# A change to a kernel

A Trainium2 kernel in Tile for eight cores. Each change is traced through the code before it is run; then its result is given, and at the end why.

## The inputs

From the reference program:

~~~python
kernel_name = 'mk_flamingo_gated_d1_seqx_r8_243b42'
~~~

The reference program's inputs, by name, type and shape, before any split over the cores:

~~~text
x: bfloat16 [8, 128, 512]
ctx_4096: bfloat16 [8, 128, 512]
g_xattn: bfloat16 [1]
g_ffn: bfloat16 [1]
L0_xattn_Wq: bfloat16 [512, 512]
L0_xattn_bq: bfloat16 [512]
L0_xattn_Wk: bfloat16 [512, 128]
L0_xattn_bk: bfloat16 [128]
L0_xattn_Wv: bfloat16 [512, 128]
L0_xattn_bv: bfloat16 [128]
L0_xattn_Wo: bfloat16 [512, 512]
L0_xattn_bo: bfloat16 [512]
L0_ffn_w1: bfloat16 [1792, 512]
L0_ffn_w1_scale: bfloat16 [14, 4]
L0_ffn_w3: bfloat16 [1792, 512]
L0_ffn_w3_scale: bfloat16 [14, 4]
L0_ffn_w2: bfloat16 [512, 1792]
L0_ffn_w2_scale: bfloat16 [4, 14]
~~~

## The kernel

This version passes the check below.

~~~python
import concourse.bass as bass
import concourse.tile as tile
from concourse import mybir
from concourse.libnrt import PhysicalAddress, get_dma_mask_from_physical, logical_to_physical_core_id
BF = mybir.dt.bfloat16
F32 = mybir.dt.float32
ACT = mybir.ActivationFunctionType
ALU = mybir.AluOpType
AX = mybir.AxisListType
GROUPS = [list(range(8))]
CORES = ("core_a", "core_b", "hbm")
QUAD = ("core_a", "core_b")
def input_shard_spec():
    return {
        "x": (CORES, None, None),
        "ctx_4096": (CORES, None, None),
        "L0_ffn_w1": ("hbm", QUAD),
        "L0_ffn_w1_scale": ("hbm", QUAD),
        "L0_ffn_w3": ("hbm", QUAD),
        "L0_ffn_w3_scale": ("hbm", QUAD),
        "L0_ffn_w2": (QUAD, "hbm"),
        "L0_ffn_w2_scale": (QUAD, "hbm"),
    }
def peers(arm):
    node = arm.node_id_4 & 1
    base = arm.logical - arm.logical % 8
    at = [PhysicalAddress.from_phys(logical_to_physical_core_id(base + r, node, trn_type="TRN2")) for r in range(8)]
    return arm.logical % 8, at
def die_masks(me, at):
    near = [r for r in range(8) if get_dma_mask_from_physical(me.phys, at[r].phys) == 0xFFFF]
    far = [r for r in range(8) if r not in near]
    far_mask = get_dma_mask_from_physical(me.phys, at[far[0]].phys)
    return near, 0xFFFF & ~far_mask, far, far_mask
def norm_stats(nc, pool, src, eps, name):
    st = pool.tile([128, 6], F32, name=name + "_st")
    mv = pool.tile([128, 2], F32, name=name + "_mv")
    ln = pool.tile([128, 1], F32, name=name + "_ln")
    rs = pool.tile([128, 1], F32, name=name + "_rs")
    nc.vector.bn_stats(out=st[:], in_=src)
    nc.vector.bn_aggr(out=mv[:], in_=st[:])
    nc.scalar.activation(ln[:], mv[:, 1:2], ACT.Ln, bias=eps)
    nc.scalar.activation(rs[:], ln[:], ACT.Exp, scale=-0.5)
    return mv[:, 0:1], rs[:]
def kernel(tc, ins, outs):
    nc = tc.nc
    out = outs[0]
    P = 128
    w1, w3, w2 = ins["L0_ffn_w1"], ins["L0_ffn_w3"], ins["L0_ffn_w2"]
    with (
        tc.sbuf_pool(name="sb", bufs=1) as sb,
        tc.psum_pool(name="ps", bufs=1) as ps,
        tc.manual_schedule(),
    ):
        def sbt(name, shape, dtype=BF, **kw):
            return sb.tile(shape, dtype, name=name, **kw)
        def pst(name, shape, tag, dtype=F32):
            return ps.tile(shape, dtype, name=name, tag=tag, bufs=1 if tag in "YM" else 2)
        x, cx = sbt("x", [P, 512]), sbt("cx", [P, 512])
        wk, wv = sbt("wk", [P, 4, 128]), sbt("wv", [P, 4, 128])
        wq = [sbt(f"wq{i}", [P, 2, 512]) for i in range(2)]
        wo = [sbt(f"wo{g}", [P, 512]) for g in range(4)]
        raw = [sbt(f"raw{k}", [P, 7, 128]) for k in range(3)]
        sc1, sc3, sc2 = sbt("sc1", [P, 7]), sbt("sc3", [P, 7]), sbt("sc2", [P, 7])
        sc2f = sbt("sc2f", [P, 7], F32)
        bq, bk, bv, bo = sbt("bq", [1, 512]), sbt("bk", [1, 128]), sbt("bv", [1, 128]), sbt("bo", [1, 512])
        bot = sbt("bot", [1, 512])
        gg, tg = sbt("gg", [P, 2]), sbt("tg", [P, 2], F32)
        wqr = ins["L0_xattn_Wq"][:, :].rearrange("(t p) n -> p t n", t=4)
        wor = ins["L0_xattn_Wo"][:, :].rearrange("(h g d) n -> g h d n", h=8, g=4)
        def spread(name):
            return ins[name][:, :].rearrange("a b -> (a b)").partition_broadcast(P)
        nc.scalar.preload_act_table_set("natural_log_exp_and_others")
        nc.sync.dma_start(out=x[:], in_=ins["x"][0, :, :])
        nc.scalar.dma_start(out=cx[:], in_=ins["ctx_4096"][0, :, :])
        nc.sync.dma_start(out=wk[:], in_=ins["L0_xattn_Wk"][:, :].rearrange("(p t) n -> p t n", t=4))
        nc.scalar.dma_start(out=wq[0][:], in_=wqr[:, 0:2, :])
        nc.sync.dma_start(out=wq[1][:], in_=wqr[:, 2:4, :])
        nc.sync.dma_start(out=raw[2][:], in_=w2[:, :].rearrange("p (j i) -> p j i", i=128))
        nc.scalar.dma_start(out=wv[:], in_=ins["L0_xattn_Wv"][:, :].rearrange("(p t) n -> p t n", t=4))
        nc.sync.dma_start(out=raw[0][:], in_=w1[:, :].rearrange("(j p) d -> p j d", p=P))
        nc.scalar.dma_start(out=raw[1][:], in_=w3[:, :].rearrange("(j p) d -> p j d", p=P))
        nc.sync.dma_start(out=sc2[:], in_=spread("L0_ffn_w2_scale"))
        nc.sync.dma_start(out=sc1[:], in_=spread("L0_ffn_w1_scale"))
        nc.sync.dma_start(out=sc3[:], in_=spread("L0_ffn_w3_scale"))
        for g in range(4):
            nc.sync.dma_start(out=wo[g][:], in_=wor[g])
        nc.sync.dma_start(out=bo[:], in_=ins["L0_xattn_bo"][:].unsqueeze(0))
        zero = sbt("zero", [P, 512])
        ident, nident = sbt("ident", [P, P]), sbt("nident", [P, P])
        ones, m8 = sbt("ones", [1, P]), sbt("m8", [P, 8])
        eps = sbt("eps", [P, 1], F32)
        v = sbt("v", [P, 8, 17])
        nc.vector.memset(ident[:], 0.0)
        nc.vector.memset(zero[:], 0.0)
        nc.vector.memset(m8[:], 1.0)
        nc.vector.memset(nident[:], 0.0)
        nc.vector.memset(ones[:], 1.0)
        nc.vector.memset(eps[:], 1e-5)
        nc.vector.memset(v[:], 1.0)
        nc.gpsimd.affine_select(out=ident[:], in_=ident[:], compare_op=ALU.not_equal, fill=1.0, base=0, pattern=[[-1, P]], channel_multiplier=1)
        nc.gpsimd.dma_start(out=bk[:], in_=ins["L0_xattn_bk"][:].unsqueeze(0))
        nc.gpsimd.dma_start(out=bq[:].rearrange("o (g h d) -> o g h d", g=4, h=8), in_=ins["L0_xattn_bq"][:].unsqueeze(0).rearrange("o (h g d) -> o g h d", h=8, g=4))
        nc.gpsimd.affine_select(out=m8[:], in_=m8[:], compare_op=ALU.is_ge, fill=0.0, base=0, pattern=[[-16, 8]], channel_multiplier=1)
        nc.gpsimd.affine_select(out=m8[:], in_=m8[:], compare_op=ALU.is_ge, fill=0.0, base=15, pattern=[[16, 8]], channel_multiplier=-1)
        nc.gpsimd.affine_select(out=nident[:], in_=nident[:], compare_op=ALU.not_equal, fill=-1.0, base=0, pattern=[[-1, P]], channel_multiplier=1)
        nc.gpsimd.dma_start(out=gg[:, 0:1], in_=ins["g_xattn"][:].partition_broadcast(P))
        nc.gpsimd.dma_start(out=gg[:, 1:2], in_=ins["g_ffn"][:].partition_broadcast(P))
        nc.gpsimd.dma_start(out=bv[:], in_=ins["L0_xattn_bv"][:].unsqueeze(0))
        d_ps = pst("d_ps", [P, 512], "W")
        def keep_warm(n, cols=512, into=d_ps):
            for _ in range(n):
                nc.tensor.matmul(into[:, 0:cols], zero[:, 0:128], zero[:, 0:cols], start=True, stop=True)
        keep_warm(5)
        mean, rstd = norm_stats(nc, sb, x[:], eps[:], "ln1")
        ct_ps, ct = pst("ct_ps", [P, 4, 128], "S", BF), sbt("ct", [P, 4, 128])
        cols = cx[:].rearrange("q (p t) -> q t p", t=4)
        for t in range(4):
            nc.tensor.transpose(ct_ps[:, t, :], cols[:, t, :], ident[:])
        nc.vector.tensor_copy(ct[:], ct_ps[:])
        keep_warm(2)
        k_ps = pst("k_ps", [P, 128], "T")
        for t in range(4):
            nc.tensor.matmul(k_ps[:], wk[:, t, :], ct[:, t, :], start=t == 0, stop=False)
        nc.tensor.matmul(k_ps[:], bk[:], ones[:], start=False, stop=True)
        wqp = [sbt(f"wqp{t}", [P, 4, 8, 16]) for t in range(4)]
        def permute(copy, t):
            copy(wqp[t][:], wq[t // 2][:, t % 2, :].rearrange("p (h g d) -> p g h d", h=8, g=4))
        permute(nc.scalar.copy, 0)
        xn = [sbt(f"xn{c}", [P, 256]) for c in range(2)]
        xt_ps, xt = pst("xt_ps", [P, 4, 128], "M", BF), [sbt(f"xt{c}", [P, 2, 128]) for c in range(2)]
        for c in range(2):
            nc.vector.tensor_scalar(xn[c][:], x[:, 256 * c : 256 * c + 256], mean, rstd, ALU.subtract, ALU.mult)
            for t in range(2):
                nc.tensor.transpose(xt_ps[:, 2 * c + t, :], xn[c][:, 128 * t : 128 * t + 128], ident[:])
            nc.scalar.copy(xt[c][:], xt_ps[:, 2 * c : 2 * c + 2, :])
        keep_warm(2, 256)
        permute(nc.vector.tensor_copy, 1)
        km = [sbt(f"km{u}", [P, 4, 128]) for u in range(2)]
        def masked(u):
            nc.vector.tensor_tensor(km[u][:], k_ps[:].unsqueeze(1).to_broadcast([P, 4, 128]), m8[:, 4 * u : 4 * u + 4].unsqueeze(2).to_broadcast([P, 4, 128]), ALU.mult)
        masked(0)
        permute(nc.vector.tensor_copy, 2)
        permute(nc.vector.tensor_copy, 3)
        masked(1)
        q_ps = pst("q_ps", [P, 4, 128], "W")
        qt = [sbt(f"qt{g}", [P, 128]) for g in range(4)]
        def query(g):
            for t in range(4):
                nc.tensor.matmul(q_ps[:, g, :], wqp[t][:, g].rearrange("p h d -> p (h d)"), xt[t // 2][:, t % 2, :], start=t == 0, stop=False)
            nc.tensor.matmul(q_ps[:, g, :], bq[:, 128 * g : 128 * g + 128], ones[:], start=False, stop=True)
            nc.scalar.copy(qt[g][:], q_ps[:, g, :])
        s_ps, t_ps, pts, y_pss = {}, {}, {}, {}
        yt = [sbt(f"yt{g}", [P, 128]) for g in range(4)]
        def scores(i):
            s_ps[i] = pst("s_ps", [P, 4, 128], "S")
            nc.tensor.matmul(s_ps[i][:], qt[i // 2][:], km[i % 2][:], start=True, stop=True)
        def row_max(i):
            mx = sbt("mx", [P, 4], bufs=3)
            nc.vector.tensor_reduce(out=mx[:], in_=s_ps[i][:], axis=AX.X, op=ALU.max)
            return mx
        def probs(i, mx):
            g, u = divmod(i, 2)
            t_ps[i] = pst("t_ps", [P, 4, 128], "T")
            for h in range(4):
                nc.tensor.matmul(t_ps[i][:, h, :], km[u][:, h, :], qt[g][:], start=True, stop=False)
                nc.tensor.matmul(t_ps[i][:, h, :], mx[:, h : h + 1].to_broadcast([P, 128]), nident[:], start=False, stop=True)
            pts[i] = sbt("pt", [P, 4, 128], bufs=3)
            nc.scalar.activation(pts[i][:], t_ps[i][:], ACT.Exp, scale=0.25)
        def values(i):
            g, u = divmod(i, 2)
            if u == 0:
                y_pss[g] = pst("y_ps", [P, 8, 17], "Y")
            for h in range(4):
                nc.tensor.matmul(y_pss[g][:, 4 * u + h, :], pts[i][:, h, :], v[:, 4 * u + h, :], start=True, stop=True)
        def normalize(g):
            rc = sbt("rc", [P, 8], F32, bufs=2)
            nc.vector.reciprocal(rc[:], y_pss[g][:, :, 16])
            y = sbt("y", [P, 8, 16], bufs=2)
            nc.vector.tensor_tensor(y[:], y_pss[g][:, :, 0:16], rc[:].unsqueeze(2).to_broadcast([P, 8, 16]), ALU.mult)
            return y
        def flip(g, y):
            yt_ps = pst("yt_ps", [P, 128], "M", BF)
            nc.tensor.transpose(yt_ps[:], y[:].rearrange("p h d -> p (h d)"), ident[:])
            nc.scalar.activation(yt[g][:], yt_ps[:], ACT.Copy, scale=tg[:, 0:1])
        mine = [sbt("mineA", [P, 2, 4, 128]), sbt("mineB", [P, 2, 3, 128]), sbt("mineC", [P, 7, 128])]
        full = [sbt("fullA", [P, 8, 2, 4, 128]), sbt("fullB", [P, 8, 2, 3, 128]), sbt("fullC", [P, 8, 7, 128])]
        scaled = {}
        def prescale(k, part):
            js = slice(0, 4) if part == 0 else slice(4, 7)
            n = js.stop - js.start
            scaled[k, part] = sbt(f"scaled{k}{part}", [P, n, 128])
            nc.gpsimd.tensor_tensor(scaled[k, part][:], raw[k][:, js, :], (sc1, sc3)[k][:, js].unsqueeze(2).to_broadcast([P, n, 128]), ALU.mult)
        def flip_w2():
            tp = pst("w_ps", [P, 7, 128], "W", BF)
            for j in range(7):
                nc.tensor.transpose(tp[:, j, :], raw[2][:, j, :], ident[:])
            nc.vector.tensor_tensor(mine[2][:, 0:4], tp[:, 0:4], sc2[:, 0:4].unsqueeze(2).to_broadcast([P, 4, 128]), ALU.mult)
            for j in range(4, 7):
                nc.scalar.activation(mine[2][:, j], tp[:, j], ACT.Copy, scale=sc2f[:, j : j + 1])
        def flip_w13(part):
            n = 4 - part
            tp = pst("w_ps", [P, 2, n, 128], "W", BF)
            for k in range(2):
                for j in range(n):
                    src = scaled[k, part][:, j] if (k, part) in scaled else raw[k][:, 4 * part + j]
                    nc.tensor.transpose(tp[:, k, j, :], src, ident[:])
            nc.scalar.copy(mine[part][:, 0], tp[:, 0])
            if part == 0:
                nc.vector.tensor_tensor(mine[0][:, 1], tp[:, 1], sc3[:, 0:4].unsqueeze(2).to_broadcast([P, 4, 128]), ALU.mult)
            else:
                nc.vector.tensor_copy(mine[1][:, 1], tp[:, 1])
        o_ps = None
        with tc.collective(replica_groups=GROUPS, shared_outs=[f[:] for f in full], sems=3) as cc:
            query(0)
            query(1)
            scores(0)
            nc.scalar.activation(tg[:], gg[:], ACT.Exp, scale=2.0)
            v_ps = pst("v_ps", [P, 128], "T")
            for t in range(4):
                nc.tensor.matmul(v_ps[:], ct[:, t, :], wv[:, t, :], start=t == 0, stop=False)
            nc.tensor.matmul(v_ps[:], ones[:], bv[:], start=False, stop=True)
            scores(1)
            mx = row_max(0)
            nc.vector.tensor_scalar(tg[:], tg[:], 1.0, None, ALU.add)
            nc.vector.reciprocal(tg[:], tg[:])
            nc.vector.tensor_scalar(tg[:], tg[:], -2.0, 1.0, ALU.mult, ALU.add)
            nc.vector.tensor_copy(sc2f[:], sc2[:])
            query(2)
            query(3)
            for i in range(8):
                probs(i, mx)
                if i + 1 < 8:
                    mx = row_max(i + 1)
                if i + 2 < 8:
                    scores(i + 2)
                if i == 0:
                    nc.vector.tensor_copy(v[:, :, 0:16], v_ps[:].rearrange("p (h d) -> p h d", h=8))
                    flip_w2()
                    prescale(0, 0)
                    for arm in tc.SwitchCoreId([mybir.EngineType.Pool], n=256):
                        rank, at = peers(arm)
                        near, near_mask, far, far_mask = die_masks(at[rank], at)
                        cc.remote_dma_fused([
                            bass.RemoteDMATransfer(
                                dma_engine_mask=mask, src=mine[2][:],
                                dsts=[bass.Dst(full[2][:, rank], rid=at[r].rid, pnc=at[r].pnc, write_sem=cc.sems[2].sem) for r in side])
                            for side, mask in ((near, near_mask), (far, far_mask))])
                if i > 0:
                    values(i - 1)
                if i >= 2 and i % 2 == 0:
                    y = normalize(i // 2 - 1)
                if i >= 3 and i % 2 == 1:
                    flip(i // 2 - 1, y)
                if i == 3:
                    prescale(0, 1)
                    flip_w13(0)
                    na = cc.remote_dma_broadcast_einops(full[0][:], mine[0][:], remote_sem=cc.sems[0], repeat="R p k j c -> S p R k j c")
                    prescale(1, 1)
                if i == 5:
                    flip_w13(1)
                    nb = cc.remote_dma_broadcast_einops(full[1][:], mine[1][:], remote_sem=cc.sems[1], repeat="R p k j c -> S p R k j c")
                    nc.gpsimd.tensor_scalar(bot[:], bo[:], tg[0:1, 0:1], None, ALU.mult)
                if i == 6:
                    o_ps = pst("o_ps", [P, 512], "W")
                    nc.tensor.matmul(o_ps[:], ident[:], x[:], start=True, stop=False)
                    nc.tensor.matmul(o_ps[:], ones[:], bot[:], start=False, stop=False)
                    for g in range(2):
                        nc.tensor.matmul(o_ps[:], yt[g][:], wo[g][:], start=False, stop=False)
            values(7)
            y = normalize(3)
            nc.tensor.matmul(o_ps[:], yt[2][:], wo[2][:], start=False, stop=False)
            flip(3, y)
            nc.tensor.matmul(o_ps[:], yt[3][:], wo[3][:], start=False, stop=True)
            cc.wait_inc(cc.sems[0], na, acquire=[full[0][:]])
            cc.wait_inc(cc.sems[1], nb, acquire=[full[1][:]])
            cc.wait_inc(cc.sems[2], 64, acquire=[full[2][:]])
        mean, rstd = norm_stats(nc, sb, o_ps[:], eps[:], "ln2")
        keep_warm(7, into=pst("d2_ps", [P, 512], "Y"))
        x2 = [sbt(f"x2{c}", [P, 256]) for c in range(2)]
        x2t_ps, x2t = pst("x2t_ps", [P, 4, 128], "M", BF), [sbt(f"x2t{c}", [P, 2, 128]) for c in range(2)]
        for c in range(2):
            nc.vector.tensor_scalar(x2[c][:], o_ps[:, 256 * c : 256 * c + 256], mean, rstd, ALU.subtract, ALU.mult)
        for c in range(2):
            for t in range(2):
                nc.tensor.transpose(x2t_ps[:, 2 * c + t, :], x2[c][:, 128 * t : 128 * t + 128], ident[:])
            (nc.scalar.copy if c == 0 else nc.vector.tensor_copy)(x2t[c][:], x2t_ps[:, 2 * c : 2 * c + 2, :])
        x1 = sbt("x1", [P, 512], F32)
        nc.scalar.copy(x1[:], o_ps[:])
        ht = [sbt(f"ht{j}", [P, 2, 128]) for j in range(7)]
        for j in range(7):
            f_ps = pst("f_ps", [P, 2, 2, 128], "S" if j % 2 else "T")
            part, jj = (0, j) if j < 4 else (1, j - 4)
            for k in range(2):
                for m in range(2):
                    for t in range(4):
                        nc.tensor.matmul(f_ps[:, k, m, :], full[part][:, 2 * t + m, k, jj, :], x2t[t // 2][:, t % 2, :], start=t == 0, stop=t == 3)
            sg = sbt("sg", [P, 2, 128], bufs=2)
            nc.scalar.activation(sg[:], f_ps[:, 0], ACT.Silu)
            nc.vector.tensor_tensor(ht[j][:], sg[:], f_ps[:, 1], ALU.mult)
        yo = [sbt(f"yo{c}", [P, 256]) for c in range(2)]
        every = [sbt(f"every{c}", [P, 8, 256]) for c in range(2)]
        for c in range(2):
            fo = pst("fo", [P, 2, 128], "W")
            for j in range(7):
                for m in range(2):
                    nc.tensor.matmul(fo[:], ht[j][:, m, :], full[2][:, 4 * c + m : 4 * c + 4 : 2, j, :], start=j == 0 and m == 0, stop=j == 6 and m == 1)
            nc.vector.scalar_tensor_tensor(out=yo[c][:], in0=fo[:].rearrange("p a b -> p (a b)"), scalar=tg[:, 1:2], in1=x1[:, 256 * c : 256 * c + 256], op0=ALU.mult, op1=ALU.add)
        with tc.collective(replica_groups=GROUPS, shared_outs=[e[:] for e in every], sems=2) as cc:
            n = [cc.remote_dma_broadcast_einops(every[c][:], yo[c][:], remote_sem=cc.sems[c], repeat="R p f -> S p R f") for c in range(2)]
            for c in range(2):
                cc.wait_inc(cc.sems[c], n[c], acquire=[every[c][:]])
        for c in range(2):
            nc.sync.dma_start(out=out[:, :, 256 * c : 256 * c + 256].rearrange("b s d -> s b d"), in_=every[c][:])
~~~

## The check

Each version is built for the chip and then run in the instruction-level simulator with its race detector on. The run must end, and the outputs must be finite and agree with the reference within bounds. A version can fail by a data race, a semaphore race, a deadlock, NaN or inf, wrong values, a read of memory that it has not written, or a refusal by the build. The simulator fills memory that was never written with NaN and refuses most reads of bytes that still belong to an earlier tile. Tile gives a tile its slot at its first write; tiles of one tag take their slots in the order in which the code first writes them, while other ready work may be reordered; a deadlock over slots is found when the kernel is built.

## Change 1, to the kernel above

~~~diff
--- before.py
+++ after.py
@@ -54,42 +54,42 @@
         def sbt(name, shape, dtype=BF, **kw):
             return sb.tile(shape, dtype, name=name, **kw)
         def pst(name, shape, tag, dtype=F32):
-            return ps.tile(shape, dtype, name=name, tag=tag, bufs=1 if tag in "YM" else 2)
+            return ps.tile(shape, dtype, name=name, tag=tag, bufs=2 if tag in "ST" else 1)
         x, cx = sbt("x", [P, 512]), sbt("cx", [P, 512])
         wk, wv = sbt("wk", [P, 4, 128]), sbt("wv", [P, 4, 128])
         wq = [sbt(f"wq{i}", [P, 2, 512]) for i in range(2)]
         wo = [sbt(f"wo{g}", [P, 512]) for g in range(4)]
         raw = [sbt(f"raw{k}", [P, 7, 128]) for k in range(3)]
-        sc1, sc3, sc2 = sbt("sc1", [P, 7]), sbt("sc3", [P, 7]), sbt("sc2", [P, 7])
-        sc2f = sbt("sc2f", [P, 7], F32)
+        sc = [sbt(f"sc{k}", [P, 7]) for k in range(3)]
         bq, bk, bv, bo = sbt("bq", [1, 512]), sbt("bk", [1, 128]), sbt("bv", [1, 128]), sbt("bo", [1, 512])
-        bot = sbt("bot", [1, 512])
         gg, tg = sbt("gg", [P, 2]), sbt("tg", [P, 2], F32)
         wqr = ins["L0_xattn_Wq"][:, :].rearrange("(t p) n -> p t n", t=4)
         wor = ins["L0_xattn_Wo"][:, :].rearrange("(h g d) n -> g h d n", h=8, g=4)
-        def spread(name):
-            return ins[name][:, :].rearrange("a b -> (a b)").partition_broadcast(P)
+        def load_scale(k):
+            name = f"L0_ffn_w{(1, 3, 2)[k]}_scale"
+            nc.gpsimd.dma_start(out=sc[k][:], in_=ins[name][:, :].rearrange("a b -> (a b)").partition_broadcast(P))
         nc.scalar.preload_act_table_set("natural_log_exp_and_others")
         nc.sync.dma_start(out=x[:], in_=ins["x"][0, :, :])
         nc.scalar.dma_start(out=cx[:], in_=ins["ctx_4096"][0, :, :])
         nc.sync.dma_start(out=wk[:], in_=ins["L0_xattn_Wk"][:, :].rearrange("(p t) n -> p t n", t=4))
         nc.scalar.dma_start(out=wq[0][:], in_=wqr[:, 0:2, :])
         nc.sync.dma_start(out=wq[1][:], in_=wqr[:, 2:4, :])
+        nc.scalar.dma_start(out=wv[:], in_=ins["L0_xattn_Wv"][:, :].rearrange("(p t) n -> p t n", t=4))
         nc.sync.dma_start(out=raw[2][:], in_=w2[:, :].rearrange("p (j i) -> p j i", i=128))
-        nc.scalar.dma_start(out=wv[:], in_=ins["L0_xattn_Wv"][:, :].rearrange("(p t) n -> p t n", t=4))
-        nc.sync.dma_start(out=raw[0][:], in_=w1[:, :].rearrange("(j p) d -> p j d", p=P))
-        nc.scalar.dma_start(out=raw[1][:], in_=w3[:, :].rearrange("(j p) d -> p j d", p=P))
-        nc.sync.dma_start(out=sc2[:], in_=spread("L0_ffn_w2_scale"))
-        nc.sync.dma_start(out=sc1[:], in_=spread("L0_ffn_w1_scale"))
-        nc.sync.dma_start(out=sc3[:], in_=spread("L0_ffn_w3_scale"))
+        nc.sync.dma_start(out=raw[1][:], in_=w3[:, :].rearrange("(j p) d -> p j d", p=P))
+        nc.scalar.dma_start(out=raw[0][:], in_=w1[:, :].rearrange("(j p) d -> p j d", p=P))
         for g in range(4):
             nc.sync.dma_start(out=wo[g][:], in_=wor[g])
         nc.sync.dma_start(out=bo[:], in_=ins["L0_xattn_bo"][:].unsqueeze(0))
         zero = sbt("zero", [P, 512])
         ident, nident = sbt("ident", [P, P]), sbt("nident", [P, P])
-        ones, m8 = sbt("ones", [1, P]), sbt("m8", [P, 8])
+        ones, onest, m8 = sbt("ones", [1, P]), sbt("onest", [1, P]), sbt("m8", [P, 8])
         eps = sbt("eps", [P, 1], F32)
         v = sbt("v", [P, 8, 17])
+        km = [sbt(f"km{u}", [P, 4, 128]) for u in range(2)]
+        qa = [[sbt(f"qa{u}{c}", [P, 2, 128]) for c in range(2)] for u in range(2)]
+        mxe = [[sbt(f"mxe{u}{c}", [P, 128]) for c in range(2)] for u in range(2)]
+        half = [slice(0, 64), slice(64, 128)]
         nc.vector.memset(ident[:], 0.0)
         nc.vector.memset(zero[:], 0.0)
         nc.vector.memset(m8[:], 1.0)
@@ -98,15 +98,26 @@
         nc.vector.memset(eps[:], 1e-5)
         nc.vector.memset(v[:], 1.0)
         nc.gpsimd.affine_select(out=ident[:], in_=ident[:], compare_op=ALU.not_equal, fill=1.0, base=0, pattern=[[-1, P]], channel_multiplier=1)
+        for u in range(2):
+            nc.vector.tensor_copy(km[u][half[1 - u]], ident[half[1 - u], 64 * (1 - u) : 64 * (1 - u) + 4].unsqueeze(2).to_broadcast([64, 4, 128]))
         nc.gpsimd.dma_start(out=bk[:], in_=ins["L0_xattn_bk"][:].unsqueeze(0))
         nc.gpsimd.dma_start(out=bq[:].rearrange("o (g h d) -> o g h d", g=4, h=8), in_=ins["L0_xattn_bq"][:].unsqueeze(0).rearrange("o (h g d) -> o g h d", h=8, g=4))
+        load_scale(2)
         nc.gpsimd.affine_select(out=m8[:], in_=m8[:], compare_op=ALU.is_ge, fill=0.0, base=0, pattern=[[-16, 8]], channel_multiplier=1)
+        load_scale(0)
         nc.gpsimd.affine_select(out=m8[:], in_=m8[:], compare_op=ALU.is_ge, fill=0.0, base=15, pattern=[[16, 8]], channel_multiplier=-1)
+        load_scale(1)
         nc.gpsimd.affine_select(out=nident[:], in_=nident[:], compare_op=ALU.not_equal, fill=-1.0, base=0, pattern=[[-1, P]], channel_multiplier=1)
         nc.gpsimd.dma_start(out=gg[:, 0:1], in_=ins["g_xattn"][:].partition_broadcast(P))
+        for c in range(2):
+            for u in range(2):
+                nc.gpsimd.memset(qa[u][c][half[1 - u]], 0.0)
         nc.gpsimd.dma_start(out=gg[:, 1:2], in_=ins["g_ffn"][:].partition_broadcast(P))
         nc.gpsimd.dma_start(out=bv[:], in_=ins["L0_xattn_bv"][:].unsqueeze(0))
-        d_ps = pst("d_ps", [P, 512], "W")
+        for c in range(2):
+            for u in range(2):
+                nc.gpsimd.memset(mxe[u][c][:], 0.0)
+        d_ps = pst("d_ps", [P, 512], "X")
         def keep_warm(n, cols=512, into=d_ps):
             for _ in range(n):
                 nc.tensor.matmul(into[:, 0:cols], zero[:, 0:128], zero[:, 0:cols], start=True, stop=True)
@@ -116,8 +127,8 @@
         cols = cx[:].rearrange("q (p t) -> q t p", t=4)
         for t in range(4):
             nc.tensor.transpose(ct_ps[:, t, :], cols[:, t, :], ident[:])
+        keep_warm(1)
         nc.vector.tensor_copy(ct[:], ct_ps[:])
-        keep_warm(2)
         k_ps = pst("k_ps", [P, 128], "T")
         for t in range(4):
             nc.tensor.matmul(k_ps[:], wk[:, t, :], ct[:, t, :], start=t == 0, stop=False)
@@ -127,45 +138,53 @@
             copy(wqp[t][:], wq[t // 2][:, t % 2, :].rearrange("p (h g d) -> p g h d", h=8, g=4))
         permute(nc.scalar.copy, 0)
         xn = [sbt(f"xn{c}", [P, 256]) for c in range(2)]
-        xt_ps, xt = pst("xt_ps", [P, 4, 128], "M", BF), [sbt(f"xt{c}", [P, 2, 128]) for c in range(2)]
+        xt = [sbt(f"xt{c}", [P, 2, 128]) for c in range(2)]
         for c in range(2):
             nc.vector.tensor_scalar(xn[c][:], x[:, 256 * c : 256 * c + 256], mean, rstd, ALU.subtract, ALU.mult)
+            xt_ps = pst("xt_ps", [P, 2, 128], "MS"[c], BF)
             for t in range(2):
-                nc.tensor.transpose(xt_ps[:, 2 * c + t, :], xn[c][:, 128 * t : 128 * t + 128], ident[:])
-            nc.scalar.copy(xt[c][:], xt_ps[:, 2 * c : 2 * c + 2, :])
-        keep_warm(2, 256)
+                nc.tensor.transpose(xt_ps[:, t, :], xn[c][:, 128 * t : 128 * t + 128], ident[:])
+            nc.scalar.copy(xt[c][:], xt_ps[:])
         permute(nc.vector.tensor_copy, 1)
-        km = [sbt(f"km{u}", [P, 4, 128]) for u in range(2)]
         def masked(u):
-            nc.vector.tensor_tensor(km[u][:], k_ps[:].unsqueeze(1).to_broadcast([P, 4, 128]), m8[:, 4 * u : 4 * u + 4].unsqueeze(2).to_broadcast([P, 4, 128]), ALU.mult)
+            r = half[u]
+            nc.vector.tensor_tensor(km[u][r], k_ps[r].unsqueeze(1).to_broadcast([64, 4, 128]), m8[r, 4 * u : 4 * u + 4].unsqueeze(2).to_broadcast([64, 4, 128]), ALU.mult)
         masked(0)
         permute(nc.vector.tensor_copy, 2)
         permute(nc.vector.tensor_copy, 3)
-        masked(1)
-        q_ps = pst("q_ps", [P, 4, 128], "W")
-        qt = [sbt(f"qt{g}", [P, 128]) for g in range(4)]
-        def query(g):
-            for t in range(4):
-                nc.tensor.matmul(q_ps[:, g, :], wqp[t][:, g].rearrange("p h d -> p (h d)"), xt[t // 2][:, t % 2, :], start=t == 0, stop=False)
-            nc.tensor.matmul(q_ps[:, g, :], bq[:, 128 * g : 128 * g + 128], ones[:], start=False, stop=True)
-            nc.scalar.copy(qt[g][:], q_ps[:, g, :])
-        s_ps, t_ps, pts, y_pss = {}, {}, {}, {}
+        keep_warm(2)
+        def query(c):
+            q_ps = pst("q_ps", [P, 2, 128], "YW"[c])
+            for b in range(2):
+                g = 2 * c + b
+                for t in range(4):
+                    nc.tensor.matmul(q_ps[:, b, :], wqp[t][:, g].rearrange("p h d -> p (h d)"), xt[t // 2][:, t % 2, :], start=t == 0, stop=False)
+                nc.tensor.matmul(q_ps[:, b, :], bq[:, 128 * g : 128 * g + 128], ones[:], start=False, stop=True)
+            nc.scalar.copy(qa[0][c][half[0]], q_ps[half[0]])
+            nc.scalar.copy(qa[1][c][half[1]], q_ps[half[1]])
+        s_ps, pts, y_pss, ys = {}, {}, {}, {}
         yt = [sbt(f"yt{g}", [P, 128]) for g in range(4)]
+        def q_of(i):
+            return qa[i % 2][i // 4][:, (i // 2) % 2, :]
         def scores(i):
             s_ps[i] = pst("s_ps", [P, 4, 128], "S")
-            nc.tensor.matmul(s_ps[i][:], qt[i // 2][:], km[i % 2][:], start=True, stop=True)
+            nc.tensor.matmul(s_ps[i][:], q_of(i), km[i % 2][:], start=True, stop=True)
+        def mx_of(i):
+            return mxe[i % 2][(i // 2) % 2]
         def row_max(i):
-            mx = sbt("mx", [P, 4], bufs=3)
-            nc.vector.tensor_reduce(out=mx[:], in_=s_ps[i][:], axis=AX.X, op=ALU.max)
-            return mx
-        def probs(i, mx):
-            g, u = divmod(i, 2)
-            t_ps[i] = pst("t_ps", [P, 4, 128], "T")
+            c = 64 * (1 - i % 2)
+            nc.vector.tensor_reduce(out=mx_of(i)[:, c : c + 4], in_=s_ps[i][:], axis=AX.X, op=ALU.max)
+        def add_max(i):
+            c = 64 * (1 - i % 2)
+            m_ps = pst("m_ps", [P, 128], "X")
+            nc.tensor.matmul(m_ps[:], mx_of(i)[:], nident[:], start=True, stop=True)
+            nc.scalar.copy(q_of(i)[c : c + 4], m_ps[c : c + 4])
+        def probs(i):
+            t_ps = pst("t_ps", [P, 4, 128], "T")
             for h in range(4):
-                nc.tensor.matmul(t_ps[i][:, h, :], km[u][:, h, :], qt[g][:], start=True, stop=False)
-                nc.tensor.matmul(t_ps[i][:, h, :], mx[:, h : h + 1].to_broadcast([P, 128]), nident[:], start=False, stop=True)
+                nc.tensor.matmul(t_ps[:, h, :], km[i % 2][:, h, :], q_of(i), start=True, stop=True)
             pts[i] = sbt("pt", [P, 4, 128], bufs=3)
-            nc.scalar.activation(pts[i][:], t_ps[i][:], ACT.Exp, scale=0.25)
+            nc.scalar.activation(pts[i][:], t_ps[:], ACT.Exp, scale=0.25)
         def values(i):
             g, u = divmod(i, 2)
             if u == 0:
@@ -175,68 +194,74 @@
         def normalize(g):
             rc = sbt("rc", [P, 8], F32, bufs=2)
             nc.vector.reciprocal(rc[:], y_pss[g][:, :, 16])
-            y = sbt("y", [P, 8, 16], bufs=2)
-            nc.vector.tensor_tensor(y[:], y_pss[g][:, :, 0:16], rc[:].unsqueeze(2).to_broadcast([P, 8, 16]), ALU.mult)
-            return y
-        def flip(g, y):
+            ys[g] = sbt("y", [P, 8, 16], bufs=2)
+            nc.vector.tensor_tensor(ys[g][:], y_pss[g][:, :, 0:16], rc[:].unsqueeze(2).to_broadcast([P, 8, 16]), ALU.mult)
+        def flip(g):
             yt_ps = pst("yt_ps", [P, 128], "M", BF)
-            nc.tensor.transpose(yt_ps[:], y[:].rearrange("p h d -> p (h d)"), ident[:])
+            nc.tensor.transpose(yt_ps[:], ys[g][:].rearrange("p h d -> p (h d)"), ident[:])
             nc.scalar.activation(yt[g][:], yt_ps[:], ACT.Copy, scale=tg[:, 0:1])
         mine = [sbt("mineA", [P, 2, 4, 128]), sbt("mineB", [P, 2, 3, 128]), sbt("mineC", [P, 7, 128])]
         full = [sbt("fullA", [P, 8, 2, 4, 128]), sbt("fullB", [P, 8, 2, 3, 128]), sbt("fullC", [P, 8, 7, 128])]
         scaled = {}
-        def prescale(k, part):
-            js = slice(0, 4) if part == 0 else slice(4, 7)
+        def prescale(k, js):
             n = js.stop - js.start
-            scaled[k, part] = sbt(f"scaled{k}{part}", [P, n, 128])
-            nc.gpsimd.tensor_tensor(scaled[k, part][:], raw[k][:, js, :], (sc1, sc3)[k][:, js].unsqueeze(2).to_broadcast([P, n, 128]), ALU.mult)
+            tile = sbt(f"scaled{k}_{js.start}", [P, n, 128])
+            for j in range(n):
+                scaled[k, js.start + j] = tile[:, j]
+            nc.gpsimd.tensor_tensor(tile[:], raw[k][:, js, :], sc[k][:, js].unsqueeze(2).to_broadcast([P, n, 128]), ALU.mult)
         def flip_w2():
             tp = pst("w_ps", [P, 7, 128], "W", BF)
             for j in range(7):
-                nc.tensor.transpose(tp[:, j, :], raw[2][:, j, :], ident[:])
-            nc.vector.tensor_tensor(mine[2][:, 0:4], tp[:, 0:4], sc2[:, 0:4].unsqueeze(2).to_broadcast([P, 4, 128]), ALU.mult)
-            for j in range(4, 7):
-                nc.scalar.activation(mine[2][:, j], tp[:, j], ACT.Copy, scale=sc2f[:, j : j + 1])
+                nc.tensor.transpose(tp[:, j, :], scaled[2, j], ident[:])
+            nc.scalar.copy(mine[2][:], tp[:])
         def flip_w13(part):
-            n = 4 - part
+            js = slice(0, 4) if part == 0 else slice(4, 7)
+            n = js.stop - js.start
             tp = pst("w_ps", [P, 2, n, 128], "W", BF)
-            for k in range(2):
-                for j in range(n):
-                    src = scaled[k, part][:, j] if (k, part) in scaled else raw[k][:, 4 * part + j]
-                    nc.tensor.transpose(tp[:, k, j, :], src, ident[:])
+            for j in range(n):
+                nc.tensor.transpose(tp[:, 1, j, :], raw[1][:, js.start + j], ident[:])
+            for j in range(n):
+                nc.tensor.transpose(tp[:, 0, j, :], scaled[0, js.start + j], ident[:])
+            nc.vector.tensor_tensor(mine[part][:, 1], tp[:, 1], sc[1][:, js].unsqueeze(2).to_broadcast([P, n, 128]), ALU.mult)
             nc.scalar.copy(mine[part][:, 0], tp[:, 0])
-            if part == 0:
-                nc.vector.tensor_tensor(mine[0][:, 1], tp[:, 1], sc3[:, 0:4].unsqueeze(2).to_broadcast([P, 4, 128]), ALU.mult)
-            else:
-                nc.vector.tensor_copy(mine[1][:, 1], tp[:, 1])
-        o_ps = None
-        with tc.collective(replica_groups=GROUPS, shared_outs=[f[:] for f in full], sems=3) as cc:
+        with tc.collective(replica_groups=GROUPS, shared_outs=[f[:] for f in full], sems=4) as cc:
+            prescale(2, slice(0, 7))
+            prescale(0, slice(0, 4))
             query(0)
+            scores(0)
+            masked(1)
+            row_max(0)
             query(1)
-            scores(0)
-            nc.scalar.activation(tg[:], gg[:], ACT.Exp, scale=2.0)
+            scores(1)
             v_ps = pst("v_ps", [P, 128], "T")
             for t in range(4):
                 nc.tensor.matmul(v_ps[:], ct[:, t, :], wv[:, t, :], start=t == 0, stop=False)
             nc.tensor.matmul(v_ps[:], ones[:], bv[:], start=False, stop=True)
-            scores(1)
-            mx = row_max(0)
-            nc.vector.tensor_scalar(tg[:], tg[:], 1.0, None, ALU.add)
-            nc.vector.reciprocal(tg[:], tg[:])
-            nc.vector.tensor_scalar(tg[:], tg[:], -2.0, 1.0, ALU.mult, ALU.add)
-            nc.vector.tensor_copy(sc2f[:], sc2[:])
-            query(2)
-            query(3)
-            for i in range(8):
-                probs(i, mx)
-                if i + 1 < 8:
-                    mx = row_max(i + 1)
+            for i in range(10):
+                if i < 8:
+                    add_max(i)
                 if i + 2 < 8:
                     scores(i + 2)
+                if 1 <= i <= 8:
+                    probs(i - 1)
+                if i + 1 < 8:
+                    row_max(i + 1)
                 if i == 0:
                     nc.vector.tensor_copy(v[:, :, 0:16], v_ps[:].rearrange("p (h d) -> p h d", h=8))
+                if i == 1:
+                    nc.scalar.activation(tg[:], gg[:], ACT.Exp, scale=2.0)
+                    nc.vector.tensor_scalar(tg[:], tg[:], 1.0, None, ALU.add)
+                    nc.vector.reciprocal(tg[:], tg[:])
+                    nc.vector.tensor_scalar(tg[:], tg[:], -2.0, 1.0, ALU.mult, ALU.add)
+                    nc.vector.tensor_scalar(onest[:], ones[:], tg[0:1, 0:1], None, ALU.mult)
+                if i >= 2:
+                    values(i - 2)
+                if i >= 3 and i % 2 == 1:
+                    normalize((i - 3) // 2)
+                if i >= 4 and i % 2 == 0:
+                    flip((i - 4) // 2)
+                if i == 2:
                     flip_w2()
-                    prescale(0, 0)
                     for arm in tc.SwitchCoreId([mybir.EngineType.Pool], n=256):
                         rank, at = peers(arm)
                         near, near_mask, far, far_mask = die_masks(at[rank], at)
@@ -244,48 +269,41 @@
                             bass.RemoteDMATransfer(
                                 dma_engine_mask=mask, src=mine[2][:],
                                 dsts=[bass.Dst(full[2][:, rank], rid=at[r].rid, pnc=at[r].pnc, write_sem=cc.sems[2].sem) for r in side])
-                            for side, mask in ((near, near_mask), (far, far_mask))])
-                if i > 0:
-                    values(i - 1)
-                if i >= 2 and i % 2 == 0:
-                    y = normalize(i // 2 - 1)
-                if i >= 3 and i % 2 == 1:
-                    flip(i // 2 - 1, y)
-                if i == 3:
-                    prescale(0, 1)
+                            for side, mask in ((near, near_mask), (far, far_mask))], local_sem=cc.sems[3])
+                    prescale(0, slice(4, 7))
+                if i == 4:
                     flip_w13(0)
                     na = cc.remote_dma_broadcast_einops(full[0][:], mine[0][:], remote_sem=cc.sems[0], repeat="R p k j c -> S p R k j c")
-                    prescale(1, 1)
                 if i == 5:
                     flip_w13(1)
                     nb = cc.remote_dma_broadcast_einops(full[1][:], mine[1][:], remote_sem=cc.sems[1], repeat="R p k j c -> S p R k j c")
-                    nc.gpsimd.tensor_scalar(bot[:], bo[:], tg[0:1, 0:1], None, ALU.mult)
-                if i == 6:
+                if i == 7:
                     o_ps = pst("o_ps", [P, 512], "W")
                     nc.tensor.matmul(o_ps[:], ident[:], x[:], start=True, stop=False)
-                    nc.tensor.matmul(o_ps[:], ones[:], bot[:], start=False, stop=False)
+                    nc.tensor.matmul(o_ps[:], onest[:], bo[:], start=False, stop=False)
                     for g in range(2):
                         nc.tensor.matmul(o_ps[:], yt[g][:], wo[g][:], start=False, stop=False)
-            values(7)
-            y = normalize(3)
             nc.tensor.matmul(o_ps[:], yt[2][:], wo[2][:], start=False, stop=False)
-            flip(3, y)
+            flip(3)
             nc.tensor.matmul(o_ps[:], yt[3][:], wo[3][:], start=False, stop=True)
+            cc.wait_inc(cc.sems[3], 16, acquire_for_writing=[mine[2][:]], block_collective=True)
             cc.wait_inc(cc.sems[0], na, acquire=[full[0][:]])
             cc.wait_inc(cc.sems[1], nb, acquire=[full[1][:]])
             cc.wait_inc(cc.sems[2], 64, acquire=[full[2][:]])
-        mean, rstd = norm_stats(nc, sb, o_ps[:], eps[:], "ln2")
-        keep_warm(7, into=pst("d2_ps", [P, 512], "Y"))
-        x2 = [sbt(f"x2{c}", [P, 256]) for c in range(2)]
-        x2t_ps, x2t = pst("x2t_ps", [P, 4, 128], "M", BF), [sbt(f"x2t{c}", [P, 2, 128]) for c in range(2)]
-        for c in range(2):
-            nc.vector.tensor_scalar(x2[c][:], o_ps[:, 256 * c : 256 * c + 256], mean, rstd, ALU.subtract, ALU.mult)
-        for c in range(2):
-            for t in range(2):
-                nc.tensor.transpose(x2t_ps[:, 2 * c + t, :], x2[c][:, 128 * t : 128 * t + 128], ident[:])
-            (nc.scalar.copy if c == 0 else nc.vector.tensor_copy)(x2t[c][:], x2t_ps[:, 2 * c : 2 * c + 2, :])
         x1 = sbt("x1", [P, 512], F32)
         nc.scalar.copy(x1[:], o_ps[:])
+        keep_warm(5, into=pst("d2_ps", [P, 512], "X"))
+        mean, rstd = norm_stats(nc, sb, o_ps[:], eps[:], "ln2")
+        nc.scalar.preload_act_table(ACT.Silu)
+        x2 = [sbt(f"x2{c}", [P, 256]) for c in range(2)]
+        x2t = [sbt(f"x2t{c}", [P, 2, 128]) for c in range(2)]
+        for c in range(2):
+            nc.vector.tensor_scalar(x2[c][:], x1[:, 256 * c : 256 * c + 256], mean, rstd, ALU.subtract, ALU.mult)
+        for c in range(2):
+            x2t_ps = pst("x2t_ps", [P, 2, 128], "MY"[c], BF)
+            for t in range(2):
+                nc.tensor.transpose(x2t_ps[:, t, :], x2[c][:, 128 * t : 128 * t + 128], ident[:])
+            nc.vector.tensor_copy(x2t[c][:], x2t_ps[:])
         ht = [sbt(f"ht{j}", [P, 2, 128]) for j in range(7)]
         for j in range(7):
             f_ps = pst("f_ps", [P, 2, 2, 128], "S" if j % 2 else "T")
@@ -300,7 +318,7 @@
         yo = [sbt(f"yo{c}", [P, 256]) for c in range(2)]
         every = [sbt(f"every{c}", [P, 8, 256]) for c in range(2)]
         for c in range(2):
-            fo = pst("fo", [P, 2, 128], "W")
+            fo = pst("fo", [P, 2, 128], "YW"[c])
             for j in range(7):
                 for m in range(2):
                     nc.tensor.matmul(fo[:], ht[j][:, m, :], full[2][:, 4 * c + m : 4 * c + 4 : 2, j, :], start=j == 0 and m == 0, stop=j == 6 and m == 1)
~~~

### Trace

1. Hunks in order.
- `pst`: two slots for tags S and T, one for every other tag; new tag X.
- Scales become the list `sc`, loaded by `load_scale` on the Pool queue. `sc2f` and `bot` go; raw loads change queue.
- New SBUF tiles `onest`, `qa`, `mxe`; `km` is declared earlier and half filled from `ident`; Pool memsets `qa` halves and `mxe`.
- `d_ps` goes to X, `keep_warm` calls move, and `xt_ps` is split over M and S.
- `masked` writes one half. `query(c)` fills tags Y and W and writes `qa`.
- `add_max` is new, with `m_ps` in X; `probs` has one matmul per head.
- `prescale` takes a slice; `flip_w2` transposes prescaled data; `flip_w13` is reordered.
- The loop has ten trips; there are four semaphores, with `local_sem` and a wait for 16.
- The tail takes `x2` from `x1`, with `x2t_ps` on M/Y, `fo` on Y/W, and a Silu preload.

2. PSUM total. S 2 + T 2 + X 1 + W 1 + Y 1 + M 1 = 8 banks, which is all of them. The largest tiles, [128, 512] fp32 and `w_ps` at 2·4·128·2 = 2048 bytes, fit one bank. `y_ps` is 8·17·4 = 544 bytes.

3. S and T slots.
- S is first written in the order `ct_ps`, `xt_ps` (c=1), s0, s1, s2 and so on. s0 needs the `ct` copy and s1 needs the `xt[1]` copy; both are written earlier.
- s2 comes at i=0 and needs `row_max(0)`, written before `query(1)`. For i=1, s3 needs `row_max(1)`, written at the end of i=0. For i=5, s7 needs `row_max(5)`, from i=4.
- T runs `k_ps`, `v_ps`, t(0), t(1). t(0), at i=1, needs `masked(1)` finished, which is written before the loop. t(1), at i=2, needs the `v` copy of i=0. Later ones need the Exp two trips back.

4. One-slot tags.
- X: `d_ps` last appears in `keep_warm(2)` before the queries; each `m_ps` is copied out in the same `add_max`; `d2_ps` follows the loop.
- Y: `q_ps` for c=0, then `y_pss`. At i=3 `values(1)` and `normalize(0)` run; at i=4 `values(2)` opens `y_pss[1]`. At i=9 `values(7)` and `normalize(3)` run. `x2t_ps` (c=1) and `fo` (c=0) follow, each after its predecessor's reader.
- W: `q_ps` for c=1, `w_ps` at i=2, 4 and 5, `o_ps` at i=7, then `fo` for c=1. `o_ps` is last read by `norm_stats` and the `x1` copy, both before `fo`.
- M: `xt_ps`, four flips, `x2t_ps`. No slot waits on a later instruction.

5. Is `km` complete before it is read? Rows `half[1 - u]` come from `ident[half[1 - u], 64 * (1 - u) : 64 * (1 - u) + 4]`, giving 1 at row 64(1-u)+h for head h and 0 elsewhere. Rows `half[u]` come from `masked(u)`. Heads 4u..4u+3 occupy rows 64u..64u+63, so the omitted half held only zeros. `masked(0)` precedes `scores(0)` and `masked(1)` precedes `scores(1)`. `masked` has one PSUM input, and both inputs and the output start on the same partition.

6. Is `qa` complete? `query(c)` writes `half[0]` of `qa[0][c]` and `half[1]` of `qa[1][c]`; the opposite halves get `nc.gpsimd.memset(qa[u][c][half[1 - u]], 0.0)`. Index check: i=5 has g=2, u=1, and `qa[1][1][:, 0, :]` holds g=2·1+0. i=7 gives `qa[1][1][:, 1, :]`, g=3. In `q_ps` the second `start=True` clears the whole bank's bits, as the Trainium skill's PSUM page states, but the b=0 group is already finished and data is kept.

7. Could a score include the max rows? `scores(i + 2)` at trip i precedes `add_max(i + 2)`, and scores 0 and 1 precede the loop. The rows are zero when scored, so zero times the delta adds nothing. The later ScalarE write into those rows is a write after read on a tile that Tile tracks.

8. The max path. For i=0, c=64: `row_max` writes `mxe[0][0][:, 64:68]`, and the matmul against `nident` gives row 64+h equal to minus the max per query. `nc.scalar.copy(q_of(i)[c : c + 4], m_ps[c : c + 4])` puts those at rows 64..67. `probs` then sums k·q plus delta times −max, the old expression. The max was bf16 before and its negation is exact. For i=1, c=0, rows 0..3 match `km[1]`. `mxe` is shared by i and i+4; `row_max(4)` at trip 3 follows `add_max(0)` at trip 0. All of `mxe` is memset, so `m_ps` is finite.

9. Scales and weights. `(1, 3, 2)[k]` names w1, w3, w2 for k=0, 1, 2, agreeing with `raw`. `prescale(2, slice(0, 7))` scales block j before the transpose by a value equal on all partitions; formerly it was applied after. The product is rounded once either way. `flip_w13` reads `scaled[0, 0..6]`: 0..3 from before the queries, 4..6 from i=2, used at i=5. k=1 is scaled by VectorE from PSUM with one PSUM operand. GpSimd touches only SBUF.

10. `tg` and `onest`. `tg` is made at i=1 and first read by `flip(0)` at i=4; `onest` is read at i=7. `onest` × `bo` rounds the gate instead of the gated bias, a bf16-level change. The shapes [1,128] and [1,512] suit `o_ps`. `yt[0]` and `yt[1]` exist after i=4 and 6; `yt[2]` after i=8; `flip(3)` precedes its matmul.

11. The semaphore count: does 16 cover both fused transfers? The masks partition 0xFFFF, so together they name 16 engines. The passing constant agrees with one increment per engine per destination: a receiver gets the near mask from near sources and the far mask from far ones, and with four of each that is 4·(near+far) = 64. On the same rule, source-side completion once per engine is 16. How `remote_dma_fused` increments `local_sem` is not printed, nor what `block_collective` does, so this closes only as consistent. `sems=4` covers index 3.

12. Tail. `x1` is copied before `x2` reads it; VectorE and ScalarE both read the `o_ps` bank, and Tile serializes such a pair. `preload_act_table(ACT.Silu)` comes after the last Ln/Exp pair; its definition is not printed. `x2t` copies are on VectorE. Added SBUF is a few KiB beside roughly 42 KiB of `full`, so no sum is needed.

13. Pool order. The fused send at i=2 waits on `flip_w2`, whose inputs come from `prescale(2, ...)` earlier on Pool; the next prescale is needed only by i=5. No cycle appears.

14. Weighing. No certain fault was met. The riskiest new access is the write of −max into live `qa` rows, closed by `scores(i + 2)` preceding `add_max(i + 2)` and by the memset and `km` delta rows. The residual risk is the unseen meaning of `local_sem` with 16, which would show as a semaphore race or a hang. The forecast is a pass.

Verdict before the run: it passes the check (chance of passing: 80 in 100).

### Result

The version passed the check.

## Why change 1 passed

A near version produced NaN or inf:

~~~text
concourse.bass_interp.WorkerFailure: Worker process crashed during simulation: 2 (exit code 1), 4 (exit code 1)
Worker 2 raised bass_rust.NonfiniteError: dt.float32@t_ps_614_set:[[512, 128], [1, 512]]_acted has 1 nonfinite elements, 0.00152587890625%
(The other workers' errors are in this exception's `raised`, and on stderr.)
~~~

From that version to this one:

~~~diff
--- before.py
+++ after.py
@@ -98,7 +98,7 @@
         nc.vector.memset(eps[:], 1e-5)
         nc.vector.memset(v[:], 1.0)
+        nc.gpsimd.affine_select(out=ident[:], in_=ident[:], compare_op=ALU.not_equal, fill=1.0, base=0, pattern=[[-1, P]], channel_multiplier=1)
         for u in range(2):
             nc.vector.tensor_copy(km[u][half[1 - u]], ident[half[1 - u], 64 * (1 - u) : 64 * (1 - u) + 4].unsqueeze(2).to_broadcast([64, 4, 128]))
-        nc.gpsimd.affine_select(out=ident[:], in_=ident[:], compare_op=ALU.not_equal, fill=1.0, base=0, pattern=[[-1, P]], channel_multiplier=1)
         nc.gpsimd.dma_start(out=bk[:], in_=ins["L0_xattn_bk"][:].unsqueeze(0))
         nc.gpsimd.dma_start(out=bq[:].rearrange("o (g h d) -> o g h d", g=4, h=8), in_=ins["L0_xattn_bq"][:].unsqueeze(0).rearrange("o (h g d) -> o g h d", h=8, g=4))
~~~

The change moves the row maximum out of `probs` and into spare rows of `qa`. The place most easily broken is the selector in `km[u][half[1 - u]]`, copied from four columns of `ident`. It must be 1 at row 64(1-u)+h for head h and 0 elsewhere, so that `probs` adds minus the maximum exactly once.

Here `nc.gpsimd.affine_select(out=ident[:], ...)` is written before the two `tensor_copy` lines. Tile takes dependencies in the order of the code, so the copies wait for the finished diagonal.

The near version has the copies above the select. They then take `ident` after `nc.vector.memset(ident[:], 0.0)` only, so every selector row is zero and no maximum is subtracted. `ACT.Exp` gets raw scores, and the message names `t_ps` through `_acted` with one nonfinite element. The passing version forms the same key and query products and they are finite, so this is an overflow of the exponential. 0.0015258789 percent is one in 65536, which is 128·512, the size of `t_ps`.

The second condition is that the spare rows stay zero until scored: `scores(i + 2)` precedes `add_max(i + 2)`, and the `qa` memsets clear the whole spare half before that.

On a chip. No chip run of this version is shown, and a pass in the simulator leaves that open.

The trace in hindsight. The forecast was right. Step 5 decided it with step 8: it gives the selector's value at row 64(1-u)+h. It does not quote the order of `affine_select` before the copies, the one point on which the near version fails.

False: step 10, that `tg` is "first read by `flip(0)` at i=4". The line that makes `onest` already reads `tg[0:1, 0:1]` at i=1, after the last `tensor_scalar` on `tg`; the order is right, so the verdict is not touched.

Step 11 rested on left-out lines: the count 16 on `local_sem` and the meaning of `block_collective`, which runs as a Pool wait. The pass settles that doubt in the simulator, as it does the unseen `preload_act_table` of step 12.

To carry over. When a constant tile is derived by copying part of another constant, check that the copy is written after the last instruction that builds its source, because Tile orders reads by the code's order and a memset alone already makes the read legal.
